# A change to a kernel

A Trainium2 kernel in raw Bass. Each change is traced through the code before it is run; then its result is given, and at the end why.

## The inputs

From the reference program:

~~~python
kernel_name = 'mk_conv_seq_d4_conv_nhwc384_r4_cfc780'
~~~

The reference program's inputs, by name, type and shape:

~~~text
x: float32 [16, 56, 56, 96]
L0_conv_mask_matrix: float32 [1024, 1, 49, 49]
L0_conv_norm1_scale: float32 [96]
L0_conv_norm1_bias: float32 [96]
L0_conv_qkv_w: float32 [96, 288]
L0_conv_qkv_b: float32 [288]
L0_conv_rel_bias_table: float32 [169, 12]
L0_conv_proj_w: float32 [96, 96]
L0_conv_proj_b: float32 [96]
L0_conv_norm2_scale: float32 [96]
L0_conv_norm2_bias: float32 [96]
L0_conv_mlp_w1: float32 [96, 384]
L0_conv_mlp_b1: float32 [384]
L0_conv_mlp_w2: float32 [384, 96]
L0_conv_mlp_b2: float32 [96]
L1_conv_norm1_w: float32 [96]
L1_conv_norm1_b: float32 [96]
L1_conv_qkv_w: float32 [96, 288]
L1_conv_qkv_b: float32 [288]
L1_conv_rel_bias_table: float32 [169, 12]
L1_conv_proj_w: float32 [96, 96]
L1_conv_proj_b: float32 [96]
L1_conv_norm2_w: float32 [96]
L1_conv_norm2_b: float32 [96]
L1_conv_mlp_w1: float32 [96, 384]
L1_conv_mlp_b1: float32 [384]
L1_conv_mlp_w2: float32 [384, 96]
L1_conv_mlp_b2: float32 [96]
L2_conv_norm1_w: float32 [96]
L2_conv_norm1_b: float32 [96]
L2_conv_qkv_w: float32 [288, 96]
L2_conv_qkv_b: float32 [288]
L2_conv_rel_bias_table: float32 [169, 12]
L2_conv_proj_w: float32 [96, 96]
L2_conv_proj_b: float32 [96]
L2_conv_norm2_w: float32 [96]
L2_conv_norm2_b: float32 [96]
L2_conv_fc1_w: float32 [384, 96]
L2_conv_fc1_b: float32 [384]
L2_conv_fc2_w: float32 [96, 384]
L2_conv_fc2_b: float32 [96]
L3_conv_ln1_g: float32 [96]
L3_conv_ln1_b: float32 [96]
L3_conv_qkv_w: float32 [96, 288]
L3_conv_qkv_b: float32 [288]
L3_conv_proj_w: float32 [96, 96]
L3_conv_proj_b: float32 [96]
L3_conv_rpb_table: float32 [169, 4]
L3_conv_ln2_g: float32 [96]
L3_conv_ln2_b: float32 [96]
L3_conv_fc1_w: float32 [96, 384]
L3_conv_fc1_b: float32 [384]
L3_conv_ln3_g: float32 [384]
L3_conv_ln3_b: float32 [384]
L3_conv_fc2_w: float32 [384, 96]
L3_conv_fc2_b: float32 [96]
~~~

## The kernel

This version passes the check below. Parts that the changes do not touch are left out, as marked.

~~~python
import numpy as np
import concourse.bass as bass
from concourse import mybir
from contextlib import ExitStack
F32 = mybir.dt.float32
ALU = mybir.AluOpType
ACT = mybir.ActivationFunctionType
AX = mybir.AxisListType
B, H, W, C = 16, 56, 56, 96
WS, SHIFT = 7, 3
N = WS * WS
NWR = H // WS
PAIRS_IMG = NWR * NWR // 2
ROW2 = 64
TOK = ROW2 + WS * WS
PAIR = 2 * N
IMGS = 4
GROUPS = B // IMGS
NP = IMGS * PAIRS_IMG
QUAD = 4
NQ = NP // QUAD
HID = 4 * C
HC = HID // 128
LAYERS = 4
EPS = 1e-5
HEADS = [12, 12, 12, 4]
KEYROW = 4 * N
TABLE = 2 * WS - 1
HALF = 54
GRP = 32
P = 128
# ... lines 32 to 46 left out
class Unit:
    def __init__(self, index, count, offset=0, pairs=0, pair_count=None):
        self.base, self.count, self.offset = index, count, offset
        self.pairs, self.pair_count = pairs, pair_count
        self.static = isinstance(index, int)
    def __add__(self, d):
        return Unit(self.base, self.count, self.offset + d, self.pairs, self.pair_count)
    def __sub__(self, d):
        return self + -d
    def pair(self, d):
        return Unit(self.pairs, self.pair_count, self.offset * QUAD + d)
    @property
    def index(self):
        return self.base + self.offset
    @property
    def done(self):
        return self.count + self.offset + 1
# ... lines 64 to 81 left out
def build(nc, d, x_in, out):
    ctx = ExitStack()
    with ctx:
        def sb(name, shape):
            return ctx.enter_context(nc.sbuf_tensor(name, shape, F32))
        def sem(name):
            return ctx.enter_context(nc.semaphore(name))
# ... lines 89 to 113 left out
        QT = sb("QT", [P, 2, QUAD, PAIR])
        room = sb("room", [P, 2 * QUAD * 2 * KEYROW])
        S = sb("S", [TOK, 2, 12 * N])
        mx = sb("mx", [TOK, 2, 12])
        PT = sb("PT", [PAIR, 4, 6, 2, N])
        Vd = sb("Vd", [PAIR, QUAD, 2, HALF])
        Vbd = sb("Vbd", [PAIR, 2, QUAD, 2, 2, HALF])
        rec = sb("rec", [TOK, QUAD * 12])
        Ot = sb("Ot", [TOK, QUAD, C])
        OT = sb("OT", [C + 1, QUAD, PAIR])
        xn4 = sb("xn4", [PAIR, 2, QUAD, C])
        h4 = sb("h4", [C + 1, 2, QUAD, PAIR])
        G = sb("G", [P, 2, HC, QUAD * PAIR])
# ... lines 127 to 135 left out
        ps = ctx.enter_context(nc.psum_tensor("ps", [P, 8, 512], F32))
# ... lines 137 to 145 left out
        s_fin = sem("group_finished")
        a_xn, a_t1, a_ht, a_v, a_vd, a_k, a_ke, a_q, a_qe = (sem(n) for n in (
            "xn_ready", "xnT_done", "hT_ready", "v_done", "v_dense_ready", "k_done", "k_ready", "q_done", "q_ready"))
        s_vb = [sem("v_even_spread"), sem("v_odd_spread")]
        a_mb, a_sc, a_bi, a_mx, a_sub, a_exp, a_pt, a_pte = (sem(n) for n in (
            "bias_masked", "scores_done", "biased", "max_ready", "sub_ready", "exp_ready", "PT_done", "PT_ready"))
# ... lines 152 to 155 left out
        s_ones = sem("output_pads_set")
        s_vones = sem("v_ones_set")
        s_stand = sem("waits_held")
        (x_bn, x_agg, x_mv), (a_bn, a_agg, a_mv), (m_bn, m_agg, m_mv) = (
# ... lines 160 to 178 left out
        PT_BANK = [3, 3, 3, 4]
        O_BANK, Z_BANK, X_BANK = 5, 6, 7
        XTps = ps[0:C, X_BANK, 0:QUAD * PAIR]
        Kps = ps[0:P, X_BANK, 0:QUAD * PAIR]
        Qps = ps[0:P, Z_BANK, 0:QUAD * PAIR]
        Vps = ps[0:PAIR, Z_BANK, 0:4 * C]
        OTps = ps[0:C, Z_BANK, 0:QUAD * P]
        Yps = ps[0:PAIR, Z_BANK, 0:QUAD * C]
        LAYER_WAITS = LAYERS * NP
        LAYER_QUADS = LAYERS * NQ
        RSTD_PHASES = 2 * LAYERS - 2
        def quad_steps(eng, base, body, full=4):
            skew, unroll = 2, 2
            pbase = base * QUAD if isinstance(base, int) else eng.snap(base * QUAD)
            for i in range(-skew, full):
                body(Unit(0, base, i, 0, pbase), i, lambda d: 0 <= i + d < NQ)
            with eng.Fori(full, NQ - skew - unroll + 1, unroll) as r:
                n = eng.snap(base + r)
                r4 = eng.snap(r * QUAD)
                n4 = eng.snap(pbase + r4)
                nc.disable_value_cache = False
                for j in range(unroll):
                    body(Unit(r, n, j, r4, n4), j, lambda d: True)
                nc.disable_value_cache = True
            for i in range(NQ - skew, NQ + skew + 1):
                body(Unit(0, base, i, 0, pbase), i, lambda d: 0 <= i + d < NQ)
        def qkv_at(l, j):
            wide = C if HEADS[l] == 12 else P
            return l * 3 * C + j * wide
        def values_of(t, nh, b):
            width = C // nh + 1
            return t[:, :, b * width:(b + 1) * width]
        def outputs_of(nh):
            width = 2 * (C // nh) + 2
            return ps[0:TOK, O_BANK, 0:QUAD * width * nh // 2].rearrange("p (j b n) -> p j b n", j=QUAD, n=width)
        def stand(eng):
            eng.sem_inc(s_stand, 1)
        def waits(eng):
            def wait(s, p):
                if not (p.static and p.index < 0):
                    eng.wait_ge(s, p.done)
            return wait
        def runs(first, last):
            A = NWR
# ... lines 223 to 237 left out
        def tokens(eng, g, store, s, first=0, last=IMGS, turn=0, turns=1):
            dram = out if store else x_in
            rows_of = x[:, bass.ds((g % 2) * NP, NP), :].rearrange("p (a j) c -> p a j c", j=4)
            for n, (q, a, j, row, col) in enumerate(runs(first, last)):
# ... lines 242 to 249 left out
                eng.dma_start(dst, src).then_inc(s, 16)
        def mask_quad(sp, g, q, slot):
            for w in range(2):
                src = bass.AP(d["L0_conv_mask_matrix"].tensor,
                              (g * NP + q * QUAD) * (2 * N * N) + w * N * N,
                              [[N, N], [2 * N * N, QUAD], [1, N]])
                sp.dma_start(mask0[ROW2 * w:ROW2 * w + N, slot, :, :], src).then_inc(s_mask[slot], 16)
        TOK_DMAS = len(list(runs(0, IMGS)))
        HALF_DMAS = len(list(runs(0, IMGS // 2)))
        LOADS = TOK_DMAS
        n_const = [0]
        def stage(l):
            return room[:, 12 * N * l:12 * N * l + HEADS[l] * N]
        def load_bias(eng, l, loaded):
            nh = HEADS[l]
            for r in range(WS):
                staged = stage(l)[WS * r:WS * (r + 1), :].rearrange("p (h a b) -> p h a b", h=nh, a=WS)
                for rk in range(WS):
                    src = bass.AP(d[names(l)["table"]].tensor, (r + rk) * TABLE,
                                  [[1, WS], [TABLE * TABLE, nh], [1, WS]])
                    eng.dma_start(staged[:, :, rk, :], src).then_inc(loaded, 16)
        @block.sync
        def _(sp):
            def load(dst, src):
                sp.dma_start(dst, src).then_inc(s_const, 16)
                n_const[0] += 16
            nc.disable_value_cache = True
            tokens(sp, 0, False, s_x, turn=0, turns=2)
            load(ident[:, :], d["ident"])
            load(kmask[:, :], d["kmask"])
            load(average[:, :], d["average"])
            for l in range(LAYERS):
                k = names(l)
                def row(name):
                    return d[k[name]].rearrange("(a n) -> a n", a=1)
                def col(name):
                    return d[k[name]].rearrange("(n a) -> n a", a=1)
                dh = C // HEADS[l]
                for rows, src in ((slice(0, C), d[k["wqkv"]]), (slice(C, C + 1), row("bqkv"))):
                    for j in range(2):
                        dst, part = wqkv[rows, qkv_at(l, j):qkv_at(l, j + 1)], src[:, C * j:C * (j + 1)]
                        if HEADS[l] == 4:
                            dst = dst.rearrange("c (h n) -> c h n", n=GRP)[:, :, 0:dh]
                            part = part.rearrange("c (h n) -> c h n", n=dh)
                        load(dst, part)
                    for a in range(2):
                        at = qkv_at(l, 2) + a * (C // 2)
                        load(wqkv[rows, at:at + C // 2].rearrange("c (t n) -> c t n", n=dh),
                             src[:, 2 * C:3 * C].rearrange("c (t a n) -> c t a n", a=2, n=dh)[:, :, a, :])
                load(wp[0:C, l, :], d[k["wp"]])
                load(wp[C:C + 1, l, :], row("bp"))
                load(w1[0:C, l, :], d[k["w1"]])
                load(w1[C:C + 1, l, :], row("c1"))
                load(w2[:, l, :, :], d[k["w2"]].rearrange("(c p) n -> p c n", p=P))
                load(c2[:, l, :], row("c2").to_broadcast([P, C]))
                for j, n in enumerate(("g1", "b1", "g2", "b2")):
                    load(gb[:, l, j:j + 1], col(n))
            for j, n in enumerate(("L3_conv_ln3_g", "L3_conv_ln3_b")):
                for c in range(HC):
                    load(gb3[:, j, c:c + 1], d[n][P * c:P * (c + 1)].rearrange("(n a) -> n a", a=1))
            sp.wait_ge(s_memset, 1)
            load(mask4[:, :, :].rearrange("p a b -> p (a b)"), d["mask4"])
            for q in range(2):
                mask_quad(sp, 0, q, q)
            for g in range(GROUPS):
                for l in range(LAYERS):
                    base = g * LAYER_QUADS + l * NQ
                    wait = waits(sp)
                    width = HEADS[l] // 2 * (C // HEADS[l] + 1)
                    def spread(i, j, on):
                        if on(1):
                            wait(a_vd, i + 1)
                            stand(sp)
                            wait(a_pv, i - 1)
                            stand(sp)
                            par = (j + 1) % 2
                            for w in range(2):
                                for a in range(2):
                                    sp.dma_start(Vbd[N * a:N * (a + 1), par, :, w, a, 0:width],
                                                 Vd[N * w:N * (w + 1), :, a, 0:width]).then_inc(s_vb[par], 16)
                        if l == 0 and on(0):
                            masked = g * NP + i.index * QUAD + QUAD
                            sp.wait_ge(a_mb, masked if i.static else sp.snap(masked))
                            stand(sp)
                            if on(2):
                                mask_quad(sp, g, i.index + 2, j % 2)
                            elif g + 1 < GROUPS:
                                mask_quad(sp, g + 1, i.index + 2 - NQ, j % 2)
                    quad_steps(sp, base, spread, 4)
                    if l == 0 and g > 0:
                        sp.wait_ge(s_fin, g)
                        tokens(sp, g - 1, True, s_out)
                    if l == 1 and g + 1 < GROUPS:
                        if g > 0:
                            sp.wait_ge(s_out, g * (16 * TOK_DMAS))
                        tokens(sp, g + 1, False, s_x)
                    if l == 2:
                        if g + 1 < GROUPS:
                            sp.wait_ge(s_x, (g + 2) * (16 * LOADS))
                        sp.sem_inc(s_next, 1)
            sp.wait_ge(m_res, GROUPS * LAYER_QUADS - NQ // 2)
            stand(sp)
            tokens(sp, GROUPS - 1, True, s_out, 0, IMGS // 2)
            sp.wait_ge(s_fin, GROUPS)
            tokens(sp, GROUPS - 1, True, s_out, IMGS // 2, IMGS, turn=0, turns=2)
            sp.wait_ge(s_out, (GROUPS - 1) * (16 * TOK_DMAS) + 2 * 16 * HALF_DMAS)
            stand(sp)
        @block.gpsimd
        def _(pool):
            for t in (mask0, room, Vbd):
                pool.memset(t[:], 0.0)
            for t in (hT, OT, h4):
                pool.memset(t[:], 1.0)
            for l in range(LAYERS):
                pool.memset(bias[l][:], 0.0)
            pool.memset(wqkv[:, qkv_at(LAYERS - 1, 0):qkv_at(LAYERS - 1, 2)].rearrange("p (h n) -> p h n", n=GRP)[:, :, C // 4:GRP], 0.0)
            pool.memset(eps[:], EPS)
            pool.memset(neghalf[:], -0.5).then_inc(s_memset, 1)
            pool.wait_ge(s_memset, 1)
            for l in range(1, LAYERS):
                load_bias(pool, l, s_braw)
            pool.wait_ge(s_braw, 16 * (LAYERS - 1) * WS * WS)
            pool.wait_ge(s_braw0, 16 * WS * WS)
            for l in range(LAYERS):
                pool.dma_start(stage(l)[ROW2:ROW2 + N, :], stage(l)[0:N, :]).then_inc(s_bsec, 16)
            with pool.Fori(0, GROUPS) as g:
                xb = pool.snap((g % 2) * NP, min_val=0, max_val=NP)
                for l in range(LAYERS):
                    base = pool.snap(g * LAYER_QUADS + l * NQ)
                    mbase = base
                    def norm(k):
                        if l == 0:
                            pool.wait_ge(s_nm, g * 2 + k + 1)
                            pool.tensor_tensor(rstd[:, 0:IMGS], vpe[:, 0:IMGS], neghalf[:, 0:IMGS],
                                               ALU.pow).then_inc(s_pow, 1)
                    def token_rstd(first, phase):
                        count = (g * RSTD_PHASES + phase) * NQ
                        count = count + first.index // QUAD if first.static else pool.snap(count + first.index // QUAD)
                        four = bass.ds(first.index, QUAD)
                        pool.tensor_tensor(rstd[:, four], mv[:, four, 1], eps[:, :], ALU.add).then_inc(s_ve, 1)
                        pool.wait_ge(s_ve, count + 1)
                        stand(pool)
                        pool.tensor_tensor(rstd[:, four], rstd[:, four], neghalf[:, :], ALU.pow).then_inc(s_rstd, 1)
# ... lines 393 to 395 left out
                    def masked(quad, j, s):
                        if s == 0:
                            loaded = (g * NQ + quad.index - j % 2 + 2) * 16
                            pool.wait_ge(s_mask[j % 2], loaded if quad.static else pool.snap(loaded))
                        masks_of = mask0[:, j % 2, s, :].unsqueeze(1).to_broadcast([TOK, 12, N])
                        pool.tensor_tensor(masked_bias[:, s % 2, :, :],
                                           bias[0][0:TOK, 0, :].rearrange("p (h k) -> p h k", k=N), masks_of,
                                           ALU.add).then_inc(a_mb, 1)
                    def attend(i, j, on):
                        for s in range(QUAD):
                            if l == 0 and s < 3 and on(0):
                                masked(i, j, s + 1)
                            if l == 0 and s == 3 and on(1):
                                masked(i + 1, j + 1, 0)
                            if on(0):
                                wait(a_mx, i.pair(s))
                                v = S[:, s % 2, 0:n].rearrange("p (h k) -> p h k", k=N)
                                m = mx[:, s % 2, 0:HEADS[l]].unsqueeze(2).to_broadcast([TOK, HEADS[l], N])
                                pool.tensor_tensor(v, v, m, ALU.subtract).then_inc(a_sub, 1)
                            if s == 0 and on(-3):
                                done = i - 3
                                wait(a_agg, done)
                                stand(pool)
                                pool.tensor_copy(mv[:, bass.ds(done.index * QUAD, QUAD), :],
                                                 agg[:, (j + 1) % 2, :, :]).then_inc(a_mv, 1)
                                if l > 0:
                                    wait(a_mv, done)
                                    token_rstd(Unit(done.index * QUAD, None), 2 * l - 1)
                            if s == 1 and l > 0 and on(2):
                                ahead = i + 2
                                four = bass.ds(ahead.index * QUAD, QUAD)
                                known = (g * RSTD_PHASES + 2 * l - 2) * NQ + ahead.index + 1
                                pool.wait_ge(s_rstd, known if i.static else pool.snap(known))
                                if on(1):
                                    wait(a_t1, i + 1)
                                pool.tensor_tensor(xn[:, :, :], x[:, bass.ds(xb + ahead.index * QUAD, QUAD), :],
                                                   mv[:, four, 0:1].to_broadcast([PAIR, QUAD, C]),
                                                   ALU.subtract).then_inc(a_xc, 1)
                            if s == 2 and l > 0 and on(2):
                                wait(a_xc, i + 2)
                                pool.tensor_tensor(xn[:, :, :], xn[:, :, :],
                                                   rstd[:, bass.ds((i + 2).index * QUAD, QUAD)].unsqueeze(2)
                                                   .to_broadcast([PAIR, QUAD, C]), ALU.mult).then_inc(a_xn, 1)
                    if l == 0:
                        pool.sem_inc(a_xc, NQ)
                    quad_steps(pool, base, attend, 4)
                    norm(1)
                    mwait = waits(pool)
                    def mlp(i, j0, on):
                        s = j0 % 2
                        if on(1):
                            p = i + 1
                            mwait(m_xn, p)
                            v = x[:, bass.ds(xb + p.index * QUAD, QUAD), :]
                            b = c2[0:PAIR, l, :].unsqueeze(1).to_broadcast([PAIR, QUAD, C])
                            pool.tensor_tensor(v, v, b, ALU.add).then_inc(m_c2, 1)
                        if l < LAYERS - 1 and on(-2):
                            mwait(m_mv, i - 2)
                            token_rstd(Unit((i - 2).index * QUAD, None), 2 * l)
                        if l == LAYERS - 1 and on(0):
                            pool.wait_ge(l_vp, g * NQ + i.index + 1)
                            pool.tensor_tensor(r3[:, s, :], vp3[:, s, :], neghalf[:, 0:QUAD],
                                               ALU.pow).then_inc(l_pow, 1)
                    quad_steps(pool, mbase, mlp)
        @block.scalar
        def _(act):
            tokens(act, 0, False, s_x, turn=1, turns=2)
            act.wait_ge(s_memset, 1)
            load_bias(act, 0, s_braw0)
            act.wait_ge(s_const, n_const[0])
            with act.Fori(0, GROUPS) as g:
                xb = act.snap((g % 2) * NP, min_val=0, max_val=NP)
                for l in range(LAYERS):
                    base = act.snap(g * LAYER_QUADS + l * NQ)
                    mbase = base
                    wait = waits(act)
                    nh = HEADS[l]
                    blocks = nh // 2
                    def attend(i, j, on):
                        o = (j + 1) % 2
                        def key_slot(a):
                            return act.activation(
                                Kbd[:, o, :, :, a, :].rearrange("p j w n -> p (j w) n"),
                                Kps[0:C, :].rearrange("p (g n) -> p g n", n=N), ACT.Copy, scale=kmask[:, a:a + 1])
                        for s in range(QUAD):
                            if l == 0 and s == 0 and on(2):
                                ahead = i + 2
                                act.wait_ge(s_nmr, g + 1)
                                if not i.static:
                                    stand(act)
                                if on(1):
                                    wait(a_t1, i + 1)
                                at = bass.ds(ahead.index * QUAD, 1)
                                act.activation(xn[:, :, :], x[:, bass.ds(xb + ahead.index * QUAD, QUAD), :],
                                               ACT.Identity, bias=nmr[:, at], scale=vpe[:, at]).then_inc(a_xn, 1)
                            e = (s + 1) % 2
                            prior = i.pair(s - 1)
                            has_prior = on(-1) if s == 0 else on(0)
                            if s == 1 and on(1):
                                wait(a_k, i + 1)
                                if nh == 12:
                                    key_slot(0)
                                else:
                                    act.activation(Kfull[:, o, :, :].rearrange("p j n -> p (j n)"), Kps,
                                                   ACT.Copy).then_inc(a_ke, 1)
                            if s == 3 and nh == 12 and on(1):
                                key_slot(3).then_inc(a_ke, 1)
                            if has_prior:
                                wait(a_sub, prior)
                                act.activation(S[:, e, 0:nh * N], S[:, e, 0:nh * N], ACT.Exp).then_inc(a_exp, 1)
                            if s == 1 and on(1):
                                rows = C if nh == 12 else P
                                wait(a_q, i + 1)
                                act.activation(QT[0:rows, o, :, :].rearrange("p j n -> p (j n)"), Qps[0:rows, :], ACT.Copy,
                                               scale=float(C // nh) ** -0.5).then_inc(a_qe, 1)
                            if s in (1, 2) and nh == 12 and on(1):
                                key_slot(s)
                            if s == 3 and on(-1):
                                wait(a_ot, i - 1)
                                act.activation(OT[0:C, :, :].rearrange("p j (w n) -> p (j w) n", w=2),
                                               OTps.rearrange("p (g n) -> p g n", n=ROW2)[:, :, 0:N],
                                               ACT.Copy).then_inc(a_ote, 1)
                            if has_prior:
                                k = min(blocks, 3)
                                banks = blocks // k
                                wait(a_pt, prior)
                                act.activation(
                                    PT[:, (s + 3) % 4, 0:blocks, :, :].rearrange("p (b t) w n -> p b (t w) n", b=banks),
                                    PTps[:, PT_BANK[l] - 3:PT_BANK[l] - 3 + banks, 0:2 * k, 0:N], ACT.Copy).then_inc(a_pte, 1)
                            if s == 3 and on(2):
                                wait(a_t1, i + 2)
                                act.activation(hT[0:C, :, :, :].rearrange("p j w n -> p (j w n)"), XTps,
                                               ACT.Identity, bias=gb[:, l, 1:2],
                                               scale=gb[:, l, 0:1]).then_inc(a_ht, 1)
                    quad_steps(act, base, attend, 4)
                    mwait = waits(act)
                    lbase = g * NQ
                    def mlp(i, j0, on):
                        s = j0 % 2
                        if on(1):
                            p, t = i + 1, (s + 1) % 2
                            mwait(m_t, p)
                            mwait(m_w1, p - 2)
                            act.activation(h4[0:C, t, :, :].rearrange("p a b -> p (a b)"),
                                           ps[0:C, t, 0:QUAD * PAIR], ACT.Identity,
                                           bias=gb[:, l, 3:4], scale=gb[:, l, 2:3]).then_inc(m_h, 1)
                        if on(0):
                            mwait(m_w1, i)
                            mwait(m_w2, i - 2)
                            func = ACT.Gelu_apprx_tanh if l == 0 else ACT.Gelu
                            act.activation(G[:, s, :, :], ps[:, 2:2 + HC, 0:QUAD * PAIR], func).then_inc(m_g, 1)
                    def mlp3(i, j0, on):
                        s = j0 % 2
                        if on(1):
                            p, t = i + 1, (s + 1) % 2
                            for j in range(QUAD):
                                act.wait_ge(l_w1, (lbase + p.index) * QUAD + j + 1)
                                if j == 0 and not (p.static and p.index < 2):
                                    act.wait_ge(l_t, lbase + p.index - 1)
                                act.activation(gl[:, t, j, :], ps[0:PAIR, 1 + j % 2, 0:HID],
                                               ACT.Gelu).then_inc(l_g, 1)
                        if on(0):
                            act.wait_ge(l_t, lbase + i.index + 1)
                            mwait(m_w2, i - 2)
                            for c in range(HC):
                                last = act.activation(G[:, s, c, :], ps[:, 3 + c, 0:QUAD * PAIR], ACT.Identity,
                                                      bias=gb3[:, 1, c:c + 1], scale=gb3[:, 0, c:c + 1])
                            last.then_inc(m_g, 1)
                        if on(2):
                            p = i + 2
                            mwait(m_t, p)
                            mwait(m_w1, p - 2)
                            act.activation(h4[0:C, s, :, :].rearrange("p a b -> p (a b)"),
                                           ps[0:C, 0, 0:QUAD * PAIR], ACT.Identity,
                                           bias=gb[:, l, 3:4], scale=gb[:, l, 2:3]).then_inc(m_h, 1)
                    quad_steps(act, mbase, mlp3 if l == LAYERS - 1 else mlp)
            act.wait_ge(s_fin, GROUPS)
            tokens(act, GROUPS - 1, True, s_out, IMGS // 2, IMGS, turn=1, turns=2)
        @block.tensor
        def _(pe):
            pe.wait_ge(s_const, n_const[0])
            pe.wait_ge(s_memset, 1)
            with pe.Fori(0, GROUPS) as g:
                for l in range(LAYERS):
                    base = pe.snap(g * LAYER_QUADS + l * NQ)
                    mbase = base
                    wait = waits(pe)
                    nh = HEADS[l]
                    blocks = nh // 2
                    Ops = outputs_of(nh)
                    def busy(bank, times):
                        for _ in range(times):
                            pe.matmul(ps[:, bank, :], ident[:, :], w2[:, :, :, :].rearrange("p l c n -> p (l c n)")[:, 0:512], start=True, stop=True)
                    def norm0(k):
                        for n in range(2):
                            busy(0, 4)
                            pe.wait_ge(s_avg, g * 8 + 4 * k + 2 * n + 1)
                            pe.matmul(ps[0:PAIR, X_BANK, 0:IMGS], average[:, :], isum[:, :],
                                      start=True, stop=True).then_inc(s_avg, 1)
                    if l == 0:
                        norm0(0)
                    def attend(i, j, on):
                        t, o = j % 2, (j + 1) % 2
                        def project(dst, which):
                            at = slice(qkv_at(l, which), qkv_at(l, which + 1))
                            return pe.matmul(dst[0:at.stop - at.start, :], wqkv[:, at],
                                             hT[:, :, :, :].rearrange("p j w n -> p (j w n)"), start=True, stop=True)
                        for s in range(QUAD):
                            e = (s + 1) % 2
                            prior, before = i.pair(s - 1), i.pair(s - 2)
                            if i.static and i.index < 0:
                                busy(0, 2 if s in (0, 3) else 1)
                            if i.static and i.index == 0 and s < 2:
                                busy(4, 2)
                            if on(0):
# ... lines 611 to 625 left out
                            if on(-1) if s < 3 else on(0):
                                wait(a_pte, i.pair(s - 3))
                                p = (s + 1) % 4
                                if s == 3:
                                    wait(a_o, i - 1)
                                    spread = (g * LAYER_QUADS + l * NQ + i.index - t + 2) * 32
                                    pe.wait_ge(s_vb[t], spread if i.static else pe.snap(spread))
                                for b in range(blocks):
                                    for w in range(2):
                                        v = values_of(Vbd[:, o if s < 3 else t, p, w, :, :], nh, b)
# ... lines 636 to 651 left out
                            if s == 2 and on(1):
                                wait(a_qe, i + 1)
                                for p in range(QUAD):
                                    last = pe.matmul(Vps[:, C * p:C * (p + 1)], hT[:, p, :, :].rearrange("p w n -> p (w n)"),
                                                     wqkv[:, qkv_at(l, 2):qkv_at(l, 2) + C], start=True, stop=True)
                                last.then_inc(a_v, 1)
                            if s == 3 and on(-1):
                                wait(a_o, i - 1)
                                if on(1):
                                    wait(a_vd, i + 1)
                                for p in range(QUAD):
                                    last = pe.transpose(OTps[:, P * p:P * p + TOK], Ot[:, p, :], ident[0:TOK, 0:TOK])
# ... lines 664 to 672 left out
                            if on(-1) if s == 0 else on(0):
                                wait(a_pte, before)
                                wait(a_exp, prior)
                                for b in range(blocks):
                                    at = PTps[:, PT_BANK[l] - 3 + b // 3, 2 * (b % 3):2 * (b % 3) + 2, :]
                                    last = pe.transpose(at.rearrange("p w q -> p (w q)")[:, 0:TOK],
# ... lines 679 to 683 left out
                    mwait = waits(pe)
                    lbase = g * NQ
                    def second(p, t):
                        mwait(m_g, p)
                        mwait(m_res, p - 2)
                        for j in range(QUAD):
                            for c in range(HC):
                                last = pe.matmul(ps[0:PAIR, 6 + t, C * j:C * (j + 1)],
                                                 G[:, t, c, PAIR * j:PAIR * (j + 1)], w2[:, l, c, :],
                                                 start=(c == 0), stop=(c == HC - 1))
                        last.then_inc(m_w2, 1)
                    def first(p, t, bank):
                        mwait(m_xn, p)
                        for j in range(QUAD):
                            last = pe.transpose(ps[0:C, bank, PAIR * j:PAIR * (j + 1)], xn4[:, t, j, :], ident[0:PAIR, 0:PAIR])
                        last.then_inc(m_t, 1)
                    def mlp(i, j0, on):
                        s = j0 % 2
                        o = (s + 1) % 2
                        if i.static and i.index < 0:
                            busy(5, 3)
                        if on(1):
# ... lines 706 to 718 left out
                    def mlp3(i, j0, on):
                        s = j0 % 2
                        o = (s + 1) % 2
                        if on(1):
                            p = i + 1
                            mwait(m_h, p)
                            for j in range(QUAD):
                                k = (lbase + p.index) * QUAD + j
                                if not (p.static and p.index * QUAD + j < 2):
                                    pe.wait_ge(l_g, k - 1)
                                last = pe.matmul(ps[0:PAIR, 1 + j % 2, 0:HID], h4[:, o, j, :], w1[:, l, :],
# ... lines 730 to 747 left out
        def _(dve):
            dve.wait_ge(s_memset, 1)
            dve.wait_ge(s_const, n_const[0])
            def stats(u, half, at, n, t, bn):
                stand(dve)
                for j in range(n):
                    last = dve.bn_stats(bst[:, t, j, :], x[:, half + (at + j), :])
                last.then_inc(bn, 1)
            def aggregate(u, n, t, bn, ag):
                dve.wait_ge(bn, u.done)
                stand(dve)
                for j in range(n):
                    last = dve.bn_aggr(agg[:, t, j, :], bst[:, t, j, :])
                last.then_inc(ag, 1)
            def keep(u, at, n, t, ag, kept):
                dve.wait_ge(ag, u.done)
                dve.tensor_copy(mv[:, bass.ds(at, n), :], agg[:, t, 0:n, :]).then_inc(kept, 1)
            def all_stats(u, half, at, n, t, bn, ag, kept):
                stats(u, half, at, n, t, bn)
                aggregate(u, n, t, bn, ag)
                keep(u, at, n, t, ag, kept)
            dve.wait_ge(s_x, 16 * LOADS)
            def load_stats(i, j, on):
                if on(0):
                    stats(i, 0, i.index * QUAD, QUAD, j % 2, x_bn)
                if on(-1):
                    aggregate(i - 1, QUAD, (j + 1) % 2, x_bn, x_agg)
                    keep(i - 1, (i - 1).index * QUAD, QUAD, (j + 1) % 2, x_agg, x_mv)
# ... lines 776 to 793 left out
            with dve.Fori(0, GROUPS) as g:
                xb = dve.snap((g % 2) * NP, min_val=0, max_val=NP)
                next_xb = dve.snap(((g + 1) % 2) * NP, min_val=0, max_val=NP)
                for l in range(LAYERS):
                    base = dve.snap(g * LAYER_QUADS + l * NQ)
                    mbase = base
                    wait = waits(dve)
                    nh = HEADS[l]
                    kind = 0 if nh == 12 else 1
                    blocks = nh // 2
                    n = nh * N
                    dh = C // nh
                    def norm(k):
                        if l > 0:
                            if k:
                                dve.wait_ge(s_rstd, (g * RSTD_PHASES + 2 * l) * NQ)
                                stand(dve)
                            return
                        if k:
                            dve.wait_ge(a_mv, base + NQ)
                        else:
                            dve.wait_ge(x_mv, (g + 1) * NQ)
                        done = g * 2 + k
                        chain = g * 8 + 4 * k
                        means = mv[:, :, 0].rearrange("p (i a) -> p i a", i=IMGS)
                        dev = vpe[:, :].rearrange("p (i a) -> p i a", i=IMGS)
                        imb = imean[:, :].unsqueeze(2).to_broadcast([PAIR, IMGS, PAIRS_IMG])
                        ch = g * 12 + 6 * k
                        dve.reduce_sum(isum[:, :], means, axis=AX.X).then_inc(s_avg, 1)
                        dve.wait_ge(s_avg, chain + 2)
                        dve.tensor_copy(imean[:, :], ps[0:PAIR, X_BANK, 0:IMGS]).then_inc(s_chain, 1)
                        dve.wait_ge(s_chain, ch + 1)
                        dve.tensor_tensor(dev, means, imb, ALU.subtract).then_inc(s_chain, 1)
                        dve.wait_ge(s_chain, ch + 2)
                        dve.tensor_tensor(vpe[:, :], vpe[:, :], vpe[:, :], ALU.mult).then_inc(s_chain, 1)
                        dve.wait_ge(s_chain, ch + 3)
                        dve.tensor_tensor(vpe[:, :], vpe[:, :], mv[:, :, 1], ALU.add).then_inc(s_chain, 1)
                        dve.wait_ge(s_chain, ch + 4)
                        dve.reduce_sum(isum[:, :], dev, axis=AX.X).then_inc(s_avg, 1)
                        dve.wait_ge(s_avg, chain + 4)
                        dve.tensor_scalar(vpe[:, 0:IMGS], ps[0:PAIR, X_BANK, 0:IMGS], EPS, None, ALU.add).then_inc(s_nm, 1)
                        dve.tensor_copy(means, imb).then_inc(s_chain, 1)
                        dve.wait_ge(s_pow, done + 1)
                        dve.tensor_copy(dev, rstd[:, 0:IMGS].unsqueeze(2).to_broadcast([PAIR, IMGS, PAIRS_IMG])
                                        ).then_inc(s_chain, 1)
                        dve.wait_ge(s_chain, ch + 6)
                        if k == 0:
                            dve.scalar_tensor_tensor(nmr[:, :], mv[:, :, 0], -1.0, vpe[:, :], ALU.mult,
                                                     ALU.mult).then_inc(s_nmr, 1)
                        stand(dve)
                    scale = vpe if l == 0 else rstd
                    def normed(dst, p):
                        return dve.tensor_scalar(dst, x[:, xb + p, :], mv[:, p, 0:1], scale[:, bass.ds(p, 1)],
                                                 ALU.subtract, ALU.mult)
                    norm(0)
                    Ops = outputs_of(nh)
                    if l in (0, 3):
                        dve.memset(Vd[:, :, :, 0:blocks * (dh + 1)].rearrange("p j a (t n) -> p (j a) t n", n=dh + 1)[:, :, :, dh],
                                   1.0).then_inc(s_vones, 1)
                    dve.memset(ps[:, O_BANK, :], 1.0).then_inc(s_ones, 1)
                    dve.wait_ge(s_ones, g * LAYERS + l + 1)
                    def attend(i, j, on):
                        t, o = j % 2, (j + 1) % 2
                        dense = Vd[:, :, :, 0:blocks * (dh + 1)].rearrange("p j a (t n) -> p (j a) t n", n=dh + 1)[:, :, :, 0:dh]
                        if l > 0 and on(0):
                            low = 2 * ((i.index % NWR + 1) // NWR)
                            if not i.static:
                                low = dve.snap(low, min_val=0, max_val=2)
                        for s in range(QUAD):
                            e = s % 2
                            if on(0):
                                u = i.pair(s)
                                if l == 0:
                                    b = masked_bias[:, e, :, :].rearrange("p h k -> p (h k)")
                                    dve.wait_ge(a_mb, g * NP + u.index + 1)
                                    if not i.static:
                                        stand(dve)
                                else:
                                    b = bias[l][0:TOK, bass.ds(low, 2), :][:, s // 3, :]
                                dst = S[:, e, 0:n]
                                groups, scores = (3, Sps) if nh == 12 else (4, Sps4)
                                b, dst = (b.rearrange("p (g n) -> p g n", g=groups),
                                          dst.rearrange("p (g n) -> p g n", g=groups))
                                wait(a_sc, u)
                                dve.tensor_tensor(dst, scores, b, ALU.add).then_inc(a_bi, 1)
                                wait(a_bi, u)
                                dve.reduce_max(mx[:, e, 0:nh], S[:, e, 0:n].rearrange("p (h k) -> p h k", k=N),
                                               axis=AX.X).then_inc(a_mx, 1)
                            if s == 0 and on(-2):
                                wait(a_y, i - 2)
                                v = x[:, bass.ds(xb + (i - 2).index * QUAD, QUAD), :]
                                dve.tensor_tensor(v, Yps.rearrange("p (a c) -> p a c", c=C), v,
                                                  ALU.add).then_inc(a_res, 1)
                            if s == 2 and on(-1):
                                wait(a_pv, i - 1)
                                outs = Ops.rearrange("p j t (a n) -> p (j t a) n", a=2)
                                dve.reciprocal(rec[:, 0:QUAD * nh], outs[:, :, dh]).then_inc(a_rec, 1)
                                wait(a_rec, i - 1)
                                dve.tensor_tensor(
                                    Ot[:, :, :].rearrange("p j (h n) -> p (j h) n", n=dh), outs[:, :, 0:dh],
                                    rec[:, 0:QUAD * nh].unsqueeze(2).to_broadcast([TOK, QUAD * nh, dh]),
                                    ALU.mult).then_inc(a_o, 1)
                            if s == 2 and on(1):
                                wait(a_v, i + 1)
                                if on(0):
                                    spread = (g * LAYER_QUADS + l * NQ + i.index - j % 2 + 2) * 32
                                    dve.wait_ge(s_vb[j % 2], spread if i.static else dve.snap(spread))
                                made = Vps.rearrange("p (g t n) -> p g t n", g=2 * QUAD, n=dh)
                                dve.tensor_copy(dense, made).then_inc(a_vd, 1)
                            if s == 1 and on(-2):
                                wait(a_res, i - 2)
                                if not (i.static and i.index < 4):
                                    wait(a_mv, i - 4)
                                stats(i - 2, xb, (i - 2).index * QUAD, QUAD, t, a_bn)
                                aggregate(i - 2, QUAD, t, a_bn, a_agg)
                    quad_steps(dve, base, attend, 4)
                    norm(1)
                    mwait = waits(dve)
                    lbase = dve.snap(g * NQ)
                    last_layer = l == LAYERS - 1
                    if last_layer:
                        dve.wait_ge(s_next, g + 1)
                        stand(dve)
                    next_count = dve.snap((g + 1) * NQ)
                    def mlp(i, j0, on):
                        s = j0 % 2
                        o = (s + 1) % 2
                        if last_layer and on(0):
                            dve.wait_ge(l_pow, lbase + i.index + 1)
                            for j in range(QUAD):
                                last = dve.tensor_scalar(gl[:, s, j, :], gl[:, s, j, :], mv3[:, s, j, 0:1],
                                                         r3[:, s, j:j + 1], ALU.subtract, ALU.mult)
                            last.then_inc(l_n, 1)
                        if on(2):
                            p = i + 2
                            mwait(m_t, p - 2)
                            for j in range(QUAD):
                                last = normed(xn4[:, s, j, :], p.index * QUAD + j)
                            last.then_inc(m_xn, 1)
                        if last_layer and on(1):
                            p = i + 1
                            for j in range(QUAD):
                                dve.wait_ge(l_g, (lbase + p.index) * QUAD + j + 1)
                                last = dve.bn_stats(bst[:, o, j, :], gl[:, o, j, :])
                            last.then_inc(l_bn, 1)
                            dve.wait_ge(l_bn, lbase + p.index + 1)
                            stand(dve)
                            for j in range(QUAD):
                                last = dve.bn_aggr(mv3[:, o, j, :], bst[:, o, j, :])
                            last.then_inc(l_mv, 1)
                            dve.wait_ge(l_mv, lbase + p.index + 1)
                            dve.tensor_scalar(vp3[:, o, :], mv3[:, o, :, 1], EPS, None, ALU.add).then_inc(l_vp, 1)
                        if last_layer and on(0):
                            u = Unit(0, next_count, i.index) if i.static else Unit(
                                i.base, dve.snap(next_count + i.base), i.offset)
                            all_stats(u, next_xb, i.index * QUAD, QUAD, s, x_bn, x_agg, x_mv)
                        if on(-1):
                            p = i - 1
                            mwait(m_w2, p)
                            mwait(m_c2, p)
                            v = x[:, bass.ds(xb + p.index * QUAD, QUAD), :]
                            dve.tensor_tensor(v, ps[0:PAIR, 6 + o, 0:QUAD * C].rearrange("p (a c) -> p a c", c=C), v,
                                              ALU.add).then_inc(m_res, 1)
                            if not last_layer:
                                mwait(m_res, p)
                                all_stats(p, xb, p.index * QUAD, QUAD, o, m_bn, m_agg, m_mv)
                    quad_steps(dve, mbase, mlp)
                dve.wait_ge(m_res, (g + 1) * (LAYERS * NQ))
                for s in (m_bn, m_agg, m_mv):
                    dve.sem_inc(s, NQ)
                dve.sem_inc(s_fin, 1)
_CONST = constants()
def kernel(**inputs):
# ... lines 967 to 970 left out
    def give(name, a):
        a = np.ascontiguousarray(a)
        arrays[name + "_dram"] = a
        d[name] = nc.dram_tensor(name + "_dram", a.shape, mybir.dt.from_np(a.dtype), kind="ExternalInput").ap()
# ... lines 975 to 984 left out
    out = nc.dram_tensor("out_0_dram", (B, H, W, C), F32, kind="ExternalOutput").ap()
# ... lines 986 to 989 left out
~~~

## The check

Each version is built for the chip and then run in the instruction-level simulator with its race detector on. The run must end, and the outputs must be finite and agree with the reference within bounds. A version can fail by a data race, a semaphore race, a deadlock, NaN or inf, wrong values, a read of memory that it has not written, or a refusal by the build. The simulator fills memory that was never written with NaN and refuses most reads of bytes that still belong to an earlier tile.

## Change 1, to the kernel above

~~~diff
--- before.py
+++ after.py
@@ -316,6 +316,8 @@
                     base = g * LAYER_QUADS + l * NQ
                     wait = waits(sp)
                     width = HEADS[l] // 2 * (C // HEADS[l] + 1)
+                    if l in (0, 3):
+                        sp.wait_ge(s_vones, 2 * g + 1 + l // 3)
                     def spread(i, j, on):
                         if on(1):
                             wait(a_vd, i + 1)
@@ -477,6 +479,8 @@
                             return act.activation(
                                 Kbd[:, o, :, :, a, :].rearrange("p j w n -> p (j w) n"),
                                 Kps[0:C, :].rearrange("p (g n) -> p g n", n=N), ACT.Copy, scale=kmask[:, a:a + 1])
+                        dh = C // nh
+                        dense = Vd[:, :, :, 0:blocks * (dh + 1)].rearrange("p j a (t n) -> p (j a) t n", n=dh + 1)[:, :, :, 0:dh]
                         for s in range(QUAD):
                             if l == 0 and s == 0 and on(2):
                                 ahead = i + 2
@@ -510,6 +514,13 @@
                                                scale=float(C // nh) ** -0.5).then_inc(a_qe, 1)
                             if s in (1, 2) and nh == 12 and on(1):
                                 key_slot(s)
+                            if s == 2 and on(1):
+                                wait(a_v, i + 1)
+                                if on(0):
+                                    spread = (g * LAYER_QUADS + l * NQ + i.index - j % 2 + 2) * 32
+                                    act.wait_ge(s_vb[j % 2], spread if i.static else act.snap(spread))
+                                made = Vps.rearrange("p (g t n) -> p g t n", g=2 * QUAD, n=dh)
+                                act.activation(dense, made, ACT.Copy).then_inc(a_vd, 1)
                             if s == 3 and on(-1):
                                 wait(a_ot, i - 1)
                                 act.activation(OT[0:C, :, :].rearrange("p j (w n) -> p (j w) n", w=2),
@@ -854,7 +865,6 @@
                     dve.wait_ge(s_ones, g * LAYERS + l + 1)
                     def attend(i, j, on):
                         t, o = j % 2, (j + 1) % 2
-                        dense = Vd[:, :, :, 0:blocks * (dh + 1)].rearrange("p j a (t n) -> p (j a) t n", n=dh + 1)[:, :, :, 0:dh]
                         if l > 0 and on(0):
                             low = 2 * ((i.index % NWR + 1) // NWR)
                             if not i.static:
@@ -893,13 +903,6 @@
                                     Ot[:, :, :].rearrange("p j (h n) -> p (j h) n", n=dh), outs[:, :, 0:dh],
                                     rec[:, 0:QUAD * nh].unsqueeze(2).to_broadcast([TOK, QUAD * nh, dh]),
                                     ALU.mult).then_inc(a_o, 1)
-                            if s == 2 and on(1):
-                                wait(a_v, i + 1)
-                                if on(0):
-                                    spread = (g * LAYER_QUADS + l * NQ + i.index - j % 2 + 2) * 32
-                                    dve.wait_ge(s_vb[j % 2], spread if i.static else dve.snap(spread))
-                                made = Vps.rearrange("p (g t n) -> p g t n", g=2 * QUAD, n=dh)
-                                dve.tensor_copy(dense, made).then_inc(a_vd, 1)
                             if s == 1 and on(-2):
                                 wait(a_res, i - 2)
                                 if not (i.static and i.index < 4):
~~~

### Trace

1. Hunks in order.
- SP, layers 0 and 3: new `sp.wait_ge(s_vones, 2 * g + 1 + l // 3)`.
- ACT `attend`: local `dh` and the `dense` view of Vd.
- ACT s==2: waits on a_v and s_vb, a Copy from Vps (bank 6) into Vd, increment of a_vd.
- DVE: `dense` removed.
- DVE s==2: the same waits, copy and a_vd increment removed.

2. Count of s_vones. DVE increments it once in each of `if l in (0, 3)`, twice per group. g=0: SP wants 1 at l=0 and 2 at l=3. g=1: 3 and 4. g=3: 7 and 8. The last increment is the eighth. DVE reaches the layer-3 memset without anything SP does after this wait: s_next is raised at the end of l==2, before it. At l=0 of a later group, SP's first act in `spread` would have been the a_vd wait anyway. No cycle here.

3. Operands. Layer 0: dh=8, blocks=6, so `dense` is [98, 8, 6, 8] with blocks of 9 columns, and `made` is 8·6·8 = 384 = 4·C. Layer 3: dh=24, blocks=2, giving [98, 8, 2, 24]. ScalarE may read PSUM and write SBUF, as the Trainium skill's PSUM page states; ACT's PT copy already uses four dimensions. `blocks` and `nh` exist in the ACT layer body, and DVE has no other printed use of `dense`.

4. Does ACT overwrite Vd while SP still reads it? In body i ACT waits for `(… + i.index - j % 2 + 2) * 32`. Quad 0: 64, the four DMAs at 16 on even parity. Quad 1: 64 on odd. Quad 30: 1024. SP cannot issue quad i+2 on that parity before a_vd of i+2, so no later DMA fills the count. At i=-1 there is no s_vb wait; the previous layer's quad 31 was waited on by PE (`pe.wait_ge(s_vb[t], spread …)`), and ACT's intervening MLP waited on m_t, issued later by PE. The first layer follows `act.wait_ge(s_memset, 1)`, after Pool's Vd memset.

5. Vd was written by DVE alone; now DVE's ones and ACT's values are unordered with each other. Do they overlap? Layer 0 ones are columns 8, 17, 26, 35, 44, 53 and values are the rest; layer 3 ones are 24 and 49, values 0–23 and 25–48. Disjoint elements. Old-layout overlaps (column 24 from layer 2) precede the memset through a_pv and the MLP. SP reads both, after s_vones and a_vd.

6. Deadlock over a_v? ACT s==2 runs Exp of pair 1, key_slot(2), then waits a_v for i+1. PE places V before its s==2 transposes, and V waits a_qe, which ACT gave at s==1. PE lines 636–651 and 611–625 are left out. However, ACT already waited at s==2 for a_pt of pair 1, made by transposes after V, and ACT signals nothing between the two positions except a_vd. Any hidden wait before V on a later ACT signal would have hung the passing code.

7. Deadlock over s_vb? Quad i needs SP body i-1: a_vd(i), given by ACT in body i-1, and a_pv(i-2), from PE body i-1. SP's preceding a_mb wait concerns quad i-2, finished by Pool in its body i-2. All lie behind ACT's position.

8. Bank 6. Q, V, OT and Y share it. V follows ACT's own Q read through a_qe; OT waits a_vd when on(1). At i=0, on(-1) is false, so that wait is skipped: what keeps the next Q off ACT's V read? The wait before `project` is left out. hT for quad i+1 is published by a_ht at ACT body i-1, s==3, after the V(i) copy at s==2, and the projection consumes that hT. ScalarE is strict FIFO per the Trainium skill's PSUM page. For twelve heads a_ke also follows at s==3.

9. Orders DVE formerly lent through a_vd. The O_BANK memset ones: was PE's first PV ordered by a_vd alone? No: PV at body 0, s==3 has `wait(a_pte, i.pair(s - 3))`, reached through a_pt, a_exp, a_sub, a_mx, all after `dve.wait_ge(s_ones, …)`. This also holds for layers 1 and 2, where s_vones is not waited on.

10. Waits DVE lost. Ot is rewritten after `wait(a_pv, i - 1)`, which PE issues after reading the previous Ot. S and mx at s==3 wait for a_sc of pair 3, issued by PE after V. The statistics at s==1 depend on a_res and a_mv. Nothing printed leaned on a_v or s_vb.

11. No fault was found. The riskiest access is ACT's write of Vd beside DVE's ones and SP's reads; the s_vb wait, the s_vones wait and the disjoint columns close it. Residual doubt lies in the hidden PE lines and register use of the added `act.snap`. The forecast is that it passes.

Verdict before the run: it passes the check (chance of passing: 82 in 100).

### Result

The version passed the check. It also gave the right result on a Trainium2 chip.

## Why change 1 passed

A near version failed with a data race:

~~~text
RaceCondition: Single-core race (core 0)
READ(Vd) without proper synchronization with prior op WRITE(Vd) which is DVE instruction #325, but this READ is only synchronized with DVE instructions through #324. The current op is SDMA packets on HWDGE queue of SP (qSPDynamicHW) engines 0,1,2,3,4,5,6 (#200 on engine 0).
Prior Instruction I-22533 : DVE Memset out=[dt.float32@Vd_set+8:[[432, 98], [9, 48]]] mode=Const constant=1065353216  update:S[v_ones_set]++1
[cut]
~~~

From that version to this one:

~~~diff
--- before.py
+++ after.py
@@ -317,4 +317,6 @@
                     wait = waits(sp)
                     width = HEADS[l] // 2 * (C // HEADS[l] + 1)
+                    if l in (0, 3):
+                        sp.wait_ge(s_vones, 2 * g + 1 + l // 3)
                     def spread(i, j, on):
                         if on(1):
~~~

The fragile place is Vd after the copy moves. In the first kernel one DVE queue wrote both the ones (`dve.memset(Vd[...], 1.0).then_inc(s_vones, 1)`) and later the values, and the values' `a_vd` was the wait SP took before its Vbd DMAs. A wait on that increment therefore also covered the earlier memset. After the change `a_vd` comes from `act.activation(dense, made, ACT.Copy)`, which by itself orders nothing about the ones.

The near version lacks `sp.wait_ge(s_vones, 2 * g + 1 + l // 3)`. Its message names the pair: SP's DMA reads Vd against a DVE Memset with `[[432, 98], [9, 48]]` at +8, the layer-0 ones with stride 9 and 48 per partition. That DMA was ordered only through DVE #324; the memset is #325.

The added wait needs 1 and 2 in group 0, up to 7 and 8 in group 3, matching two memsets per group. Layers 1 and 2 need none, since SP passed the layer-0 wait first. Within one layer, ACT's values and DVE's ones touch different elements, so those writes need no mutual order.

The deciding rule, that a reader must be ordered after the writes of every engine that wrote the bytes, by its own wait or through other engines' waits, is shown by the code and the message. This version also gave the right result on the chip; the near version on a chip is not run.

The trace in hindsight. The forecast was right. Step 5 decided it, with the counts of step 2: the ones and values have different writers, and SP waits for both. Step 6 is false at one trip: "ACT already waited at s==2 for a_pt of pair 1" does not hold at i = -1. There `has_prior` is `on(0)`, false, yet the V copy runs under `on(1)`, so its deadlock argument does not cover the first trip. Step 4 is wrong to name "Pool's Vd memset": the printed Pool code clears `Vbd`, not Vd, and the first layer's first copy needs no `s_vb` wait because no spread has read Vd before it. Steps 6, 8 and 10 lean on left-out PE lines: waits before V, the hT wait before `project`, and the place of the scores. The passing run settles the doubts about a hang there, the bank-6 order and the added `act.snap` for the simulator.

To carry over. When a copy moves to another engine, list every write of the destination buffer that the old engine's completion semaphore also covered, such as a constant pad set earlier on the same queue, and check that each reader is still ordered after those writes, by its own wait or through a wait of the new engine before its copy.
